# Attention-times-V stage reworked: plain fp32 V and turned probabilities, even and odd key tiles on two column halves, with new buffers and semaphores

A Trainium2 kernel in raw Bass, reviewed for correctness before it was run.

## The reference

~~~python
import numpy as np
import jax
import jax.numpy as jnp
def _softmax(x, axis=-1):
    return jax.nn.softmax(x, axis=axis)
def _gelu(x):
    return jax.nn.gelu(x, approximate=True)
def _silu(x):
    return jax.nn.silu(x)
def _sigmoid(x):
    return jax.nn.sigmoid(x)
def _layernorm(x, axis=-1, eps=1e-05):
    m = jnp.mean(x, axis=axis, keepdims=True)
    v = jnp.var(x, axis=axis, keepdims=True)
    return (x - m) / jnp.sqrt(v + eps)
def _scatter_add(tgt, idx, src, axis=0):
    return tgt.at[idx].add(src)
def _segment_sum(src, seg, n):
    return jax.ops.segment_sum(src, seg, n)
kernel_name = 'mk_seq_postln_d1_jaxref_r4_b59cee'
def setup_inputs(seed: int=0):
    np.random.seed(seed)
    _w = jnp.asarray
    def _L0_attn_setup():
        import jax, jax.numpy as jnp
        import numpy as np
        IN_FEATURES = 512
        HEAD_NUM = 64
        D = IN_FEATURES // HEAD_NUM
        SCALE = float(np.sqrt(D))
        key = jax.random.key(seed)
        ks = jax.random.split(key, 9)
        F = IN_FEATURES
        x = jax.random.normal(ks[0], (4, 256, F), dtype=jnp.float32)
        w = lambda k: jax.random.normal(k, (F, F), dtype=jnp.float32) * 0.02
        b = lambda k: jax.random.normal(k, (F,), dtype=jnp.float32) * 0.01
        return {'x': x, 'Wq': w(ks[1]), 'bq': b(ks[2]), 'Wk': w(ks[3]), 'bk': b(ks[4]), 'Wv': w(ks[5]), 'bv': b(ks[6]), 'Wo': w(ks[7]), 'bo': b(ks[8])}
    _L0_attn_in = _L0_attn_setup()
    def _L0_ffn_setup():
        import jax, jax.numpy as jnp
        import numpy as np
        TOPK = 6
        CAP = 256
        ROUTE_SCALE = 1.0
        key = jax.random.key(seed)
        k = jax.random.split(key, 6)
        B, T, C = (2, 512, 512)
        E, H, HS = (64, 64, 128)
        std = 0.01
        return {'x': jax.random.normal(k[0], (B, T, C), jnp.float32), 'w_gate': jax.random.normal(k[1], (C, E), jnp.float32) * std, 'w_shared_up': jax.random.normal(k[2], (C, 2 * HS), jnp.float32) * std, 'w_shared_down': jax.random.normal(k[3], (HS, C), jnp.float32) * std, 'w_up': jax.random.normal(k[4], (E, C, 2 * H), jnp.float32) * std, 'w_down': jax.random.normal(k[5], (E, H, C), jnp.float32) * std}
    _L0_ffn_in = _L0_ffn_setup()
    _d = {'L0_attn_x': _L0_attn_in['x'], 'L0_attn_Wq': _L0_attn_in['Wq'], 'L0_attn_bq': _L0_attn_in['bq'], 'L0_attn_Wk': _L0_attn_in['Wk'], 'L0_attn_bk': _L0_attn_in['bk'], 'L0_attn_Wv': _L0_attn_in['Wv'], 'L0_attn_bv': _L0_attn_in['bv'], 'L0_attn_Wo': _L0_attn_in['Wo'], 'L0_attn_bo': _L0_attn_in['bo'], 'L0_ffn_w_gate': _L0_ffn_in['w_gate'], 'L0_ffn_w_shared_up': _L0_ffn_in['w_shared_up'], 'L0_ffn_w_shared_down': _L0_ffn_in['w_shared_down'], 'L0_ffn_w_up': _L0_ffn_in['w_up'], 'L0_ffn_w_down': _L0_ffn_in['w_down']}
    _x0 = _d['L0_attn_x']
    _d['L0_attn_x'] = jax.random.normal(jax.random.fold_in(jax.random.key(seed), 1), (1, 2048, 512), dtype=_x0.dtype)
    del _x0
    return _d
def reference(L0_attn_x, L0_attn_Wq, L0_attn_bq, L0_attn_Wk, L0_attn_bk, L0_attn_Wv, L0_attn_bv, L0_attn_Wo, L0_attn_bo, L0_ffn_w_gate, L0_ffn_w_shared_up, L0_ffn_w_shared_down, L0_ffn_w_up, L0_ffn_w_down):
    def _L0_attn_ref(x, Wq, bq, Wk, bk, Wv, bv, Wo, bo):
        import jax, jax.numpy as jnp
        import numpy as np
        IN_FEATURES = 512
        HEAD_NUM = 64
        D = IN_FEATURES // HEAD_NUM
        SCALE = float(np.sqrt(D))
        B, S, F = x.shape
        d = D
        h = F // d
        q = x @ Wq + bq
        k = x @ Wk + bk
        v = x @ Wv + bv
        def to_heads(t):
            return t.reshape(B, S, d, h).transpose(0, 2, 1, 3)
        q, k, v = (to_heads(q), to_heads(k), to_heads(v))
        scores = jnp.einsum('bdsh,bdth->bdst', q, k) / SCALE
        weights = jax.nn.softmax(scores, axis=-1)
        feats = jnp.einsum('bdst,bdth->bdsh', weights, v)
        feats = feats.transpose(0, 2, 1, 3).reshape(B, S, F)
        return feats @ Wo + bo
    def _L0_ffn_ref(x, w_gate, w_shared_up, w_shared_down, w_up, w_down):
        import jax, jax.numpy as jnp
        import numpy as np
        TOPK = 6
        CAP = 256
        ROUTE_SCALE = 1.0
        B, T, C = x.shape
        E = w_gate.shape[1]
        x_flat = x.reshape(-1, C)
        N = x_flat.shape[0]
        su = x_flat @ w_shared_up
        y_s, g_s = jnp.split(su, 2, axis=-1)
        shared = jax.nn.silu(g_s) * y_s @ w_shared_down
        scores = jax.nn.sigmoid(x_flat @ w_gate)
        _, topk_idx = jax.lax.top_k(scores, TOPK)
        w = jnp.take_along_axis(scores, topk_idx, axis=-1)
        w = w / w.sum(-1, keepdims=True) * ROUTE_SCALE
        flat_e = topk_idx.reshape(-1)
        oh = jax.nn.one_hot(flat_e, E, dtype=jnp.int32)
        pos = jnp.take_along_axis(jnp.cumsum(oh, axis=0), flat_e[:, None], axis=1)[:, 0] - 1
        valid = pos < CAP
        pos_c = jnp.where(valid, pos, CAP - 1)
        token_ids = jnp.repeat(jnp.arange(N), TOPK)
        x_disp = jnp.zeros((E, CAP, C), x.dtype).at[flat_e, pos].set(x_flat[token_ids], mode='drop')
        up = jnp.einsum('ecd,edh->ech', x_disp, w_up)
        g_r, v_r = jnp.split(up, 2, axis=-1)
        h_r = jax.nn.silu(g_r) * v_r
        out_r = jnp.einsum('ech,ehd->ecd', h_r, w_down)
        y_ts = out_r[flat_e, pos_c]
        y_ts = jnp.where(valid[:, None], y_ts, 0.0)
        routed = (y_ts.reshape(N, TOPK, C) * w[:, :, None]).sum(axis=1)
        return (shared + routed).reshape(B, T, C)
    x = L0_attn_x
    x = _layernorm(x + _L0_attn_ref(x, L0_attn_Wq, L0_attn_bq, L0_attn_Wk, L0_attn_bk, L0_attn_Wv, L0_attn_bv, L0_attn_Wo, L0_attn_bo), axis=-1)
    x = _layernorm(x + _L0_ffn_ref(x, L0_ffn_w_gate, L0_ffn_w_shared_up, L0_ffn_w_shared_down, L0_ffn_w_up, L0_ffn_w_down), axis=-1)
    return x
_drawn_inputs = setup_inputs
def setup_inputs(seed=0):
    import zlib
    import numpy as np
    out = dict(_drawn_inputs(seed))
    spreads = {}
    factors = {'L0_attn_Wq': 8.0,
     'L0_attn_bq': 8.0,
     'L0_attn_Wk': 8.0,
     'L0_attn_bk': 8.0,
     'L0_attn_Wv': 7.693,
     'L0_attn_bv': 8.0,
     'L0_attn_Wo': 6.288,
     'L0_attn_bo': 5.907,
     'L0_ffn_w_gate': 8.0,
     'L0_ffn_w_shared_up': 8.0,
     'L0_ffn_w_shared_down': 8.0,
     'L0_ffn_w_up': 8.0,
     'L0_ffn_w_down': 8.0}
    for name, (base, spread) in spreads.items():
        noise = np.random.default_rng([zlib.crc32(name.encode()), seed]).standard_normal(out[name].shape)
        drawn = base * np.exp(spread * noise) if base else spread * noise
        out[name] = jnp.asarray(drawn.astype(out[name].dtype))
    for name, factor in factors.items():
        out[name] = (out[name] * factor).astype(out[name].dtype)
    return out
~~~

## The kernel before

This version passed the check below.

Parts that the change does not touch are left out, as marked.

~~~python
from contextlib import ExitStack
import numpy as np
import concourse.bass as bass
from concourse import mybir
F32 = mybir.dt.float32
F32R = mybir.dt.float32r
BF16 = mybir.dt.bfloat16
U32 = mybir.dt.uint32
ALU = mybir.AluOpType
ACT = mybir.ActivationFunctionType
AX = mybir.AxisListType
P = 128
BANK = 512
def ticks():
    now = [0]
    def to(n):
        while now[0] < n:
            now[0] += 1
            yield
    return to
def side_step(jobs):
    for job in jobs[:]:
        if next(job, "over") == "over":
            jobs.remove(job)
def build(nc, x, x_t, Wq, bq, Wk, bk, Wv, bv, Wo, bo, w_gate, w_sup, w_sdown, w_up, w_down, out):
    _, T, C = x.shape
    D = 64
    H = C // D
    SCALE = float(np.sqrt(8.0))
    E = w_gate.shape[2]
    HE = w_down.shape[1]
    HS = w_sdown.shape[0]
    KC = C // P
    TOPK, CAP, EPS = 6, 256, 1e-5
    NT = T // P
    QC = 256
    QT = QC // P
    NCH = T // QC
    HALF = T // 2
    KT4 = T // P // 4
    SKIP = 1 << 17
    WITH = C + TOPK
    CODE_E, CODE_0 = 1 << 14, 1 << 21
    ZW = WITH // 7
    ctx = ExitStack()
    with ctx:
        def sb(name, shape, dt=F32, stack=ctx):
            return stack.enter_context(nc.sbuf_tensor(name, shape, dt))
        def sem(name):
            return ctx.enter_context(nc.semaphore(name))
        def hbm(name, shape, dt=F32):
            return nc.dram_tensor(name, shape, dt).ap()
# ... lines 53 to 58 left out
        slots = [ctx.enter_context(nc.psum_tensor(f"slot{i}", [P, 2 * BANK], F32)) for i in range(3)]
        pv_acc = ctx.enter_context(nc.psum_tensor("pv_acc", [P, BANK], F32))
        misc = ctx.enter_context(nc.psum_tensor("misc", [P, BANK], F32))
# ... lines 62 to 79 left out
        q_hi = [sb("q_hi0", [P, 2 * BANK], F32R, early)]
        q_lo = [sb("q_lo0", [P, 2 * BANK], F32R, early)]
        q_hi.append(sb("q_hi1", [P, 2 * BANK], F32R, early))
        q_lo.append(sb("q_lo1", [P, 2 * BANK], F32R, early))
        x_lo = sb("x_lo", [P, NT, KC, P], F32R, early)
        early.close()
        v_pair = sb("v_pair", [P, NT, H, P], F32R, att)
        wo_sb = sb("wo_sb", [P, KC, C], F32, att)
        wg_sb = sb("wg_sb", [P, KC, E], F32, att)
        bo_all = sb("bo_all", [P, C], F32, att)
        before = sb("before", [P, P], BF16, att)
        ones_bf = sb("ones_bf", [P, P], BF16, att)
        iota_e = sb("iota_e", [P, E], F32, att)
        count_so_far = sb("count_so_far", [P, E], BF16, att)
        row_min = sb("row_min", [P, 2, QT, 2], F32, att)
        row_sum = sb("row_sum", [P, 2, QT, 2], F32, att)
        row_inv = sb("row_inv", [P, QT], F32, att)
        pro = ExitStack()
        x_hi = sb("x_hi", [P, NT, KC, P], F32R, pro)
        w_hi, w_lo = [None] * 2, [None] * 2
        w_hi[0], w_lo[0] = (sb(name, [P, KC, C], F32R, pro) for name in ("w_hi0", "w_lo0"))
        v_rows = ExitStack()
        v_gap = sb("v_gap", [P, 2, C], F32, v_rows)
        v_plain = [sb(f"v_plain{i}", [P, 2, C], F32, v_rows) for i in range(2)]
        v_rows.close()
        w_hi[1], w_lo[1] = (sb(name, [P, KC, C], F32R, pro) for name in ("w_hi1", "w_lo1"))
        bias_k = sb("bias_k", [P, KC], F32, pro)
        bias_q = sb("bias_q", [P, KC], F32, pro)
        pro.close()
        prob = sb("prob", [P, 2, QT, T], F32, att)
        p_hi = [sb(f"p_hi{i}", [P, 4, QC], F32R, att) for i in range(2)]
        p_lo = [sb(f"p_lo{i}", [P, 4, QC], F32R, att) for i in range(2)]
        q_stack = [sb(f"q_stack{i}", [P, 2, QC], F32R, att) for i in range(2)]
        acc = sb("acc", [P, QC], F32, att)
        moved = [sb("moved0", [P, QC], F32, att)]
        feats = [sb("feats0", [P, H // 2, QC], F32, att)]
        resid = [sb(f"resid{i}", [P, WITH], F32, att) for i in range(QT)]
        x1_t = sb("x1_t", [P, KC, P], F32, att)
# ... lines 118 to 142 left out
        NB, NY, NU, DEFER = 8, 4, 4, 3
# ... lines 144 to 170 left out
        NP, ND = 13 + DEFER, 6
# ... lines 172 to 179 left out
        LATE_ROWS = (0, 1, 3)
        NG, BY_PE = 7, 3
        got = [sb(f"got{i}", [P, TOPK, C]) for i in range(NG)]
        f_stats = hid[0][:, 0:12].rearrange("p (t n) -> p t n", t=2)
        f_mv = hid[0][:, 12:12 + 2 * NT].rearrange("p (t n) -> p t n", n=2)
        f_rstd, f_shift = (hid[0][:, 44 + i * NT:44 + (i + 1) * NT] for i in range(2))
        g_const, g_lo, g_vlo, g_join, g_bias, g_root, g_count = (sem(f"pool_{n}") for n in (
            "const", "p_lo", "v_lo", "join", "bias", "root", "count"))
        g_wlo, g_froot, v_uplo = sem("pool_up_lo"), sem("pool_final_root"), sem("dve_up_lo")
        p_k, p_q, p_v = (sem(f"pe_{n}") for n in ("k", "q", "v"))
        p_scores, p_turned, p_pv = (sem(f"pe_{n}") for n in ("scores", "turned", "pv"))
        p_proj, p_x1t, p_gate, p_rank = (sem(f"pe_{n}") for n in ("proj", "x1_turned", "gate", "rank"))
        p_flip, p_up, p_down = (sem(f"pe_{n}") for n in ("rows_turned", "up", "down"))
        a_xhi, a_whi, a_khi, a_qhi, a_vhi = (sem(f"act_{n}") for n in ("x_hi", "w_hi", "k_hi", "q_hi", "v_hi"))
        a_exp, a_phi, a_copy, a_acc = (sem(f"act_{n}") for n in ("exp", "p_hi", "p_copy", "acc"))
        a_x1t, a_score = sem("act_x1_turned"), sem("act_score")
        a_suphi, a_rhi, a_uphi, a_gate, a_y = (sem(f"act_{n}") for n in ("sup_hi", "rows_hi", "up_hi", "gate", "y"))
        v_xlo, v_wlo, v_klo, v_qlo, v_vadd, v_vlo = (sem(f"dve_{n}") for n in (
            "x_lo", "w_lo", "k_lo", "q_lo", "v_add", "v_lo"))
        v_min, v_lo, v_sum, v_inv = (sem(f"dve_{n}") for n in ("min", "p_lo", "sum", "inverse"))
        v_resid, v_norm = sem("dve_resid"), sem("dve_norm")
        v_meas, v_route = [sem(f"dve_measure{j}") for j in range(2)], [sem(f"dve_route{j}") for j in range(2)]
        v_suplo, v_rlo, v_gate, v_hid, v_base = (sem(f"dve_{n}") for n in (
            "sup_lo", "rows_lo", "gate", "hid", "base"))
        v_acc, v_fin, a_out = sem("dve_acc"), sem("dve_final"), sem("act_out")
        a_diag, p_comb, v_rowat, v_code = sem("act_diag"), sem("pe_combined"), sem("dve_row_at"), sem("dve_code")
# ... lines 206 to 215 left out
        SH = NT // 2 - DEFER
        NI = SH + E
# ... lines 218 to 227 left out
        STEPS, LAG = 4, 6
        LAST = NCH * H * STEPS
        NS = NT // 2
        V_LATE = 2
# ... lines 232 to 237 left out
        LEAD = 3
# ... lines 239 to 258 left out
        def wait_bank(e, take, bank):
# ... lines 260 to 262 left out
            if kind == "k":
                e.wait_ge(v_klo, 2 * n + 2)
            elif kind == "q":
                e.wait_ge(v_qlo, n + 1)
            elif kind == "v":
                e.wait_ge(v_vadd, n + 1)
            elif kind == "scores":
                e.wait_ge(v_min, n + 1)
            elif kind == "turn" and bank == 0:
                e.wait_ge(v_lo, lo_count(n, 0))
            elif kind == "turn" and n % 2:
                e.wait_ge(a_copy, n // 2 + 1)
            elif kind == "turn":
                e.wait_ge(v_lo, lo_count(n, 1))
            elif kind == "flip":
                e.wait_ge(v_rlo, n + 1)
            elif kind == "part":
                e.wait_ge(v_part, 2)
            elif kind == "up":
                e.wait_ge(v_hid, n + 1)
            elif n < SH or n >= NI:
                e.wait_ge(v_base, n + 1 if n < SH else n - E + 1)
            else:
                y_made(e, n - SH)
        def lo_count(r, half):
            return 3 * (r // 2) + (2 if r % 2 else half) + 1
        def low_by_dve(g):
            return g >= NU
        def low_made(e, g):
            if low_by_dve(g):
                e.wait_ge(v_uplo, g - NU + 1)
            else:
# ... lines 295 to 321 left out
        NZ, Z_EARLY = T * TOPK // (2 * P), 39
        bv_all = wo_sb[:, 0, :]
        AHEAD, K_ROUTE, END = NB - 1, 16, NCH - 1
        LAST_HEAD = NCH * H - 1
        wo_last = resid[QT][:, 0:C]
        P0, P1 = 22, 46
        def prologue_over(e):
            e.wait_ge(p_v, NS)
            e.wait_ge(v_vlo, NS)
            e.wait_ge(g_vlo, NS)
            e.wait_ge(a_vhi, 2 * NS)
            e.wait_ge(g_const, 5)
            e.wait_ge(d_once, 32)
            for g in range(2):
                e.wait_ge(d_qst[g], 32 * (H // 2))
        def constants_in(e):
            e.wait_ge(g_const, 5)
            e.wait_ge(d_once, 32)
        def attention_over(e):
            e.wait_ge(p_scores, LAST)
            e.wait_ge(p_pv, LAST)
        def head_out(e, m):
            if m % 2:
                e.wait_ge(d_feats, 16 * (m // 2 + 1))
            else:
                e.wait_ge(g_scaled, m + 1)
        def feats_of(c):
# ... lines 349 to 435 left out
        LAST_TILE, BESIDE, PIECES = NT - 1, NT - 4, 3
        FINAL = [range(t, t + 2) for t in range(0, BESIDE, 2)] + [range(t, t + 1) for t in range(BESIDE, NT)]
# ... lines 438 to 453 left out
        def sync(e):
# ... lines 455 to 613 left out
            for u in range(NT):
# ... lines 615 to 618 left out
                else:
                    for i in range(PIECES):
                        two = slice(2 * i, 2 * i + 2)
                        e.dma_start(got[u % NG][:, two, :], y_tiles[u][:, two, :]).then_inc(d_last[i], 16)
            e.wait_ge(d_o, 16 * NT)
            e.wait_ge(d_wo, 16)
            e.wait_ge(d_sup, 32)
        def gpsimd(e):
            e.memset(ident[:, :], 0.0).then_inc(g_const, 1)
            e.wait_ge(g_const, 1)
            e.affine_select(out=ident[:, :], in_=ident[:, :], compare_op=ALU.not_equal, fill=1.0, base=0,
                            pattern=[[-1, P]], channel_multiplier=1).then_inc(g_const, 1)
            e.memset(zeros[:, :], 0.0).then_inc(g_const, 1)
            e.memset(half_neg[:, :], -0.5)
            e.memset(count_so_far[:, :], 0.0)
            e.iota(iota_e[:, :], [[1, E]], base=0, channel_multiplier=0, allow_small_or_imprecise_dtypes=True)
            e.iota(code_row[:, :, :], [[P * TOPK, NT], [1, TOPK]], base=CODE_0, channel_multiplier=TOPK,
                   allow_small_or_imprecise_dtypes=True)
            e.iota(code_of[:, :], [[CODE_E, E]], base=CODE_0, channel_multiplier=0)
            e.memset(ones_bf[:, :], 1.0).then_inc(g_const, 1)
            e.wait_ge(g_const, 4)
            e.affine_select(out=before[:, :], in_=ones_bf[:, :], compare_op=ALU.is_gt, fill=0.0, base=0,
                            pattern=[[1, P]], channel_multiplier=-1).then_inc(g_const, 1)
            for g in range(NS):
                e.wait_ge(a_vhi, 2 * g + 2)
                src = v_plain[g % 2][:, 0, :].rearrange("p (h c) -> p h c", h=H)
                e.tensor_tensor(v_pair[:, 2 * g, :, D:P], src, v_pair[:, 2 * g, :, 0:D].bitcast(F32),
                                ALU.subtract).then_inc(g_vlo, 1)
            prologue_over(e)
            def bias_resid(c, j):
                e.wait_ge(d_resid[j], 16 * (c + 1))
                to = rows_of_chunk(c, j)
                e.tensor_tensor(to, to, bo_all[:, :], ALU.add).then_inc(g_bias, 1)
            def root(c, j):
                e.wait_ge(v_meas[j], 3 * c + 3)
                e.tensor_tensor(rstd[j][:, :], mean_var[j][:, 1:2], half_neg[:, :], ALU.pow).then_inc(g_root, 1)
            def count(c, j):
                e.wait_ge(p_rank, 2 * c + j + 1)
                e.tensor_tensor(count_so_far[:, :], count_so_far[:, :], routing_of(c, j).picked[:, :],
                                ALU.add).then_inc(g_count, 1)
            def scatter(c, j, k):
                if k == 0:
                    e.wait_ge(v_code, 2 * c + j + 1)
                e.indirect_dma_start(
                    disp_hbm, bass.IndirectOffsetOnAxis(scat[j][:, k:k + 1], 0), sent_of_chunk(c, j), None,
                    bounds_check=E * CAP - 1, oob_is_err=False).then_inc(d_scat[j], 16)
            def chunk_end(c):
                to = ticks()
                yield from to(18)
# ... lines 668 to 703 left out
                    yield from to((after(0, 0), after(0, 3))[j])
                    e.wait_ge(v_route[j], K_ROUTE * c + 12)
                    for k in range(TOPK):
                        scatter(c, j, k)
            jobs = []
            for s in range(LAST + LAG + 4):
                r = s - LAG
                if 0 <= r < LAST and r % 2:
                    m, u = divmod(r, STEPS)
                    e.wait_ge(a_copy, r // 2 + 1)
                    e.tensor_tensor(p_lo[1][:, 2:4, :], prob[:, m % 2, :, (4 * u + 2) * P:(4 * u + 4) * P],
                                    p_hi[1][:, 2:4, :].bitcast(F32), ALU.subtract).then_inc(g_lo, 1)
                side_step(jobs)
                mv, uv = divmod(s - LAG - 1, STEPS)
                if mv >= 0 and uv == STEPS - 1 and mv % H == H - 1 and mv // H < END:
                    jobs.append(chunk_end(mv // H))
                if s >= 38 and (s - 38) % 32 == 0 and (s - 38) // 32 < END:
                    bias_resid((s - 38) // 32, 0)
# ... lines 722 to 726 left out
                if mj >= 0 and uj == STEPS - 1 and mj < LAST_HEAD:
                    joined = moved[mj % 2][0:D, :]
                    e.wait_ge(a_acc, mj + 1)
                    e.wait_ge(d_moved, 16 * (mj + 1))
                    e.tensor_tensor(joined, acc[0:D, :], joined, ALU.add).then_inc(g_join, 1)
                    c, k = mj // H, (mj % H) // 2
                    if c >= 2:
                        e.wait_ge(p_proj, 2 * (c - 1))
                    e.wait_ge(g_join, mj + 1)
                    e.wait_ge(d_spread, 16 * (mj + 1))
                    e.tensor_tensor(
                        (joined if mj % 2 else feats_of(c)[0:D, k, :]).rearrange("d (j p) -> d j p", j=QT),
                        joined.rearrange("d (j p) -> d j p", j=QT),
                        inv_all[mj % 2][0:D, :].rearrange("d (p j) -> d j p", j=QT), ALU.mult).then_inc(g_scaled, 1)
                side_step(jobs)
            while jobs:
# ... lines 743 to 779 left out
        def scalar(e):
            def split_weights(i):
                m, ks = w_piece(i)
                e.wait_ge(d_w[i], 16)
                if m == 2:
                    e.wait_ge(p_k, 8)
                e.activation(w_hi[m % 2][:, ks, :], w_raw[m][:, ks, :], ACT.Copy).then_inc(a_whi, 1)
            def split_x(i):
                g, ks = x_piece(i)
                e.wait_ge(d_x[i], 16)
                e.activation(x_hi[:, 4 * g:4 * g + 4, ks, :].rearrange("p t k q -> p k t q"),
                             x_raw[g][:, ks, :].rearrange("p k (t q) -> p k t q", t=4), ACT.Copy).then_inc(a_xhi, 1)
            for i in range(KC):
                split_weights(i)
# ... lines 794 to 796 left out
            for n in range(8):
                g, pair = divmod(n, H // 2)
                e.wait_ge(p_k, n + 1)
                if n == 3:
                    e.wait_ge(v_xlo, KC + 3)
                for odd in range(2):
                    hi = slice(odd * D, (odd + 1) * D)
                    e.activation(k_stack[hi, 2 * pair + odd, g * 2 * BANK:(g + 1) * 2 * BANK],
                                 slot_of_take("k", n)[hi, :], ACT.Identity,
                                 bias=bias_k[hi, pair:pair + 1]).then_inc(a_khi, 1)
                if n < 2:
                    split_x(KC + 1 + n)
# ... lines 809 to 811 left out
            for n in range(8):
                pair, g = divmod(n, 2)
                e.wait_ge(p_q, n + 1)
                if n >= 2:
                    e.wait_ge(d_qst[g], 32 * pair)
                e.activation(q_hi[g][:, :], slot_of_take("q", n)[:, :], ACT.Identity,
                             bias=bias_q[:, pair:pair + 1]).then_inc(a_qhi, 1)
            for g in range(NS):
                e.wait_ge(v_vadd, g + 1)
                if g == 2:
                    for i in range(2):
                        e.wait_ge(d_qst[i], 32 * (H // 2))
                for t in range(2):
                    e.activation(v_pair[:, 2 * g + t, :, 0:D],
                                 v_plain[g % 2][:, t, :].rearrange("p (h c) -> p h c", h=H),
                                 ACT.Copy).then_inc(a_vhi, 1)
            constants_in(e)
            def flip_x1(c, j):
                e.wait_ge(p_x1t, 2 * c + j + 1)
                if j and c < END:
                    e.wait_ge(v_route[0], K_ROUTE * c + 9)
                elif c and not j:
                    e.wait_ge(v_route[1], K_ROUTE * (c - 1) + 9)
                e.activation(routing_of(c, j).x1_t[:, :, :], bank_of(c, j)[:, :].rearrange("p (k q) -> p k q", k=KC),
                             ACT.Copy).then_inc(a_x1t, 1)
            def raise_score(c, j):
                e.wait_ge(p_gate, 2 * c + j + 1)
                e.activation(routing_of(c, j).score[:, :], bank_of(c, j)[:, 0:E], ACT.Exp,
                             scale=-1.0).then_inc(a_score, 1)
            def chunk_end(c):
                to = ticks()
                yield from to(P0 + 2)
# ... lines 844 to 860 left out
            jobs = []
            for s in range(LAST + LAG + 4):
                r = s - LAG
                m, u = divmod(r, STEPS)
                mj, uj = divmod(r - 2, STEPS)
                if mj >= 0 and uj == STEPS - 1:
                    e.wait_ge(p_pv, STEPS * (mj + 1))
                    if mj:
                        e.wait_ge(g_join, mj)
                    e.activation(acc[:, :], pv_acc[:, 0:QC], ACT.Copy).then_inc(a_acc, 1)
                if 0 <= r < LAST:
                    view = slot_of_take("turn", r)[:, :].rearrange("p (t q) -> p t q", t=4)
                    b = u % 2
                    if r >= 2:
                        e.wait_ge(p_pv, r - 1)
                    for half in range(2):
                        two = slice(2 * half, 2 * half + 2)
                        e.wait_ge(p_turned, 2 * r + half + 1)
                        e.activation(p_hi[b][:, two, :], view[:, two, :], ACT.Copy).then_inc(a_phi, 1)
                    if u % 2:
                        e.activation(prob[:, m % 2, :, (4 * u + 2) * P:(4 * u + 4) * P], view[:, 2:4, :],
                                     ACT.Copy).then_inc(a_copy, 1)
                side_step(jobs)
                mv, uv = divmod(s - LAG - 1, STEPS)
                if mv >= 0 and uv == STEPS - 1 and mv % H == H - 1 and mv // H < END:
                    jobs.append(chunk_end(mv // H))
                if s == LAST + 4:
                    e.wait_ge(d_sup, 32)
                    head_used(e, H - 1)
                    e.activation(sup_hi[:, :, :], sup_w[:, :, :], ACT.Copy).then_inc(a_suphi, 1)
                if 3 <= s < LAST + 3:
                    me, ue = divmod(s - 3, STEPS)
                    half, j = divmod(ue, QT)
                    e.wait_ge(v_min, 4 * me + 2 + j + 1)
                    keys = prob[:, me % 2, j, half * HALF:(half + 1) * HALF]
                    e.activation(keys, keys, ACT.Exp, bias=row_min[:, me % 2, j, 1:2], scale=-1.0,
                                 accum_out=row_sum[:, me % 2, j, half:half + 1]).then_inc(a_exp, 1)
                side_step(jobs)
            attention_over(e)
            jobs = [last_end(END)]
            side_step(jobs)
            for n in range(-LEAD, NI + 1):
                for f in flips_at(n):
# ... lines 904 to 906 left out
                    e.activation(rows_hi[f % LEAD][:, :, :],
                                 slot_of_take("flip", f)[:, :].rearrange("p (k q) -> p k q", k=KC),
                                 ACT.Copy).then_inc(a_rhi, 1)
                for g in split_at(n):
                    e.wait_ge(d_up[g // 2 % NP], 16 * (g // 2 // NP + 1))
                    if g >= NU:
                        e.wait_ge(p_up, SH + g - NU + 1)
                    e.activation(up_hi[g % NU][:, :, :], up_w(g), ACT.Copy).then_inc(a_uphi, 1)
                side_step(jobs)
                i = n + 1
# ... lines 917 to 978 left out
        def vector(e):
            def split_weights(i):
                m, ks = w_piece(i)
                e.wait_ge(a_whi, i + 1)
                e.tensor_tensor(w_lo[m % 2][:, ks, :], w_raw[m][:, ks, :], w_hi[m % 2][:, ks, :].bitcast(F32),
                                ALU.subtract).then_inc(v_wlo, 1)
            def split_x(i):
                g, ks = x_piece(i)
                four = slice(4 * g, 4 * g + 4)
                e.wait_ge(a_xhi, i + 1)
                e.tensor_tensor(x_lo[:, four, ks, :].rearrange("p t k q -> p k t q"),
                                x_raw[g][:, ks, :].rearrange("p k (t q) -> p k t q", t=4),
                                x_hi[:, four, ks, :].bitcast(F32).rearrange("p t k q -> p k t q"),
                                ALU.subtract).then_inc(v_xlo, 1)
            for i in range(KC):
                split_weights(i)
# ... lines 995 to 997 left out
            for n in range(8):
                g, pair = divmod(n, H // 2)
                tok = slice(g * 2 * BANK, (g + 1) * 2 * BANK)
                for odd in range(2):
                    h, hi, lo = 2 * pair + odd, slice(odd * D, (odd + 1) * D), slice((1 - odd) * D, (2 - odd) * D)
                    e.wait_ge(a_khi, 2 * n + odd + 1)
                    e.scalar_tensor_tensor(
                        out=k_stack[lo, h, tok], in0=slot_of_take("k", n)[hi, :], scalar=bias_k[hi, pair:pair + 1],
                        in1=k_stack[hi, h, tok].bitcast(F32), op0=ALU.add, op1=ALU.subtract).then_inc(v_klo, 1)
                if n < 2:
                    split_x(KC + 1 + n)
# ... lines 1009 to 1011 left out
            for n in range(8):
                pair, g = divmod(n, 2)
                e.wait_ge(a_qhi, n + 1)
                e.scalar_tensor_tensor(
                    out=q_lo[g][:, :], in0=slot_of_take("q", n)[:, :], scalar=bias_q[:, pair:pair + 1],
                    in1=q_hi[g][:, :].bitcast(F32), op0=ALU.add, op1=ALU.subtract).then_inc(v_qlo, 1)
            e.wait_ge(d_bv, 16)
            def add_v(g):
                e.wait_ge(p_v, g + 1)
                if g >= 2:
                    e.wait_ge(v_vlo, g - 1)
                    e.wait_ge(g_vlo, g - 1)
                e.tensor_tensor(v_plain[g % 2][:, :, :],
                                slot_of_take("v", g)[:, :].rearrange("p (t n) -> p t n", t=2),
                                bv_all.unsqueeze(1).to_broadcast([P, 2, C]), ALU.add).then_inc(v_vadd, 1)
            def low_v(g):
                e.wait_ge(a_vhi, 2 * g + 2)
                e.tensor_tensor(v_pair[:, 2 * g + 1, :, D:P],
                                v_plain[g % 2][:, 1, :].rearrange("p (h c) -> p h c", h=H),
                                v_pair[:, 2 * g + 1, :, 0:D].bitcast(F32), ALU.subtract).then_inc(v_vlo, 1)
            for g in range(NS - V_LATE):
                add_v(g)
                if g < NS - V_LATE - 1:
                    low_v(g)
            constants_in(e)
            def add_resid(c, j):
                e.wait_ge(p_proj, 2 * c + j + 1)
                e.wait_ge(g_bias, 2 * c + j + 1)
                to = rows_of_chunk(c, j)
                e.tensor_tensor(to, bank_of(c, j)[:, :], to, ALU.add).then_inc(v_resid, 1)
            def add_part(j):
                bank = slot_of_take("part", 0)[:, 0:C] if j else misc[:, :]
                e.wait_ge(p_part, j + 1)
                e.wait_ge(g_bias, 2 * END + j + 1)
                to = rows_of_chunk(END, j)
                e.tensor_tensor(to, bank, to, ALU.add).then_inc(v_part, 1)
            def add_last(j):
                e.wait_ge(p_proj, 2 * END + j + 1)
                e.wait_ge(v_part, j + 1)
                e.wait_ge(v_inv, NCH * H)
                to = rows_of_chunk(END, j)
                e.scalar_tensor_tensor(out=to, in0=pv_acc[:, :], scalar=row_inv[:, j:j + 1], in1=to, op0=ALU.mult,
# ... lines 1054 to 1061 left out
            def normalize(c, j):
                e.wait_ge(g_root, 2 * c + j + 1)
                to = rows_of_chunk(c, j)
                e.tensor_scalar(to, to, mean_var[j][:, 0:1], rstd[j][:, 0:1],
                                ALU.subtract, ALU.mult).then_inc(v_norm, 1)
            def score_experts(c, j):
                own, done, at = routing_of(c, j), v_route[j], K_ROUTE * c
# ... lines 1069 to 1138 left out
            def last_end(c):
# ... lines 1140 to 1157 left out
                for j in range(2):
                    for part in (sum_top, share, keep_weights):
                        part(c, j)
            def chunk_end(c):
                to = ticks()
                yield from to(14)
# ... lines 1164 to 1181 left out
            jobs = []
            for s in range(LAST + LAG + 4):
                side_step(jobs)
                r = s - LAG
                m, u = divmod(r, STEPS)
                if 0 <= r < LAST:
                    b = u % 2
                    view = slot_of_take("turn", r)[:, :].rearrange("p (t q) -> p t q", t=4)
                    for half in range(2 - u % 2):
                        two = slice(2 * half, 2 * half + 2)
                        e.wait_ge(a_phi, 2 * r + half + 1)
                        e.tensor_tensor(p_lo[b][:, two, :], view[:, two, :], p_hi[b][:, two, :].bitcast(F32),
                                        ALU.subtract).then_inc(v_lo, 1)
                mv, uv = divmod(s - LAG - 1, STEPS)
                if mv >= 0 and uv == STEPS - 1 and mv % H == H - 1 and mv // H < END:
                    jobs.append(chunk_end(mv // H))
                if s == LAST + 5:
                    e.wait_ge(a_suphi, 1)
                    e.tensor_tensor(sup_lo[:, :, :], sup_w[:, :, :], sup_hi[:, :, :].bitcast(F32),
                                    ALU.subtract).then_inc(v_suplo, 1)
                if s < LAST:
                    ms, us = divmod(s, STEPS)
                    half, j = divmod(us, QT)
                    e.wait_ge(p_scores, s + 1)
                    if ms >= 2:
                        e.wait_ge(p_turned, 2 * ((ms - 2) * 4 + 2 * half + 1) + 2)
                        e.wait_ge(g_lo, ((ms - 2) * 4 + 2 * half + 1) // 2 + 1)
                    if half:
                        e.wait_ge(v_min, s - 1)
                    first = row_min[:, ms % 2, j, 0:1] if half else 3.0e38
                    e.tensor_scalar(
                        prob[:, ms % 2, j, half * HALF:(half + 1) * HALF], slot_of_take("scores", s)[:, :],
                        -1.0 / SCALE, first, ALU.mult, ALU.min,
                        accum_out=row_min[:, ms % 2, j, half:half + 1]).then_inc(v_min, 1)
                if s < V_LATE:
                    low_v(NS - V_LATE - 1 + s)
                    add_v(NS - V_LATE + s)
                elif s == V_LATE + 1:
                    low_v(NS - 1)
                if 0 <= r < LAST and u == 1:
                    e.wait_ge(a_exp, 4 * m + 4)
                    if m:
                        e.wait_ge(d_inv, 16 * m)
                    e.tensor_tensor(row_inv[:, :], row_sum[:, m % 2, :, 0], row_sum[:, m % 2, :, 1],
                                    ALU.add).then_inc(v_sum, 1)
                    e.wait_ge(v_sum, m + 1)
                    e.reciprocal(row_inv[:, :], row_inv[:, :]).then_inc(v_inv, 1)
                side_step(jobs)
            def add_base(n):
# ... lines 1231 to 1240 left out
            for n in range(-LEAD, NI + 1):
                for f in flips_at(n):
                    e.wait_ge(a_rhi, f + 1)
                    e.tensor_tensor(rows_lo[f % LEAD][:, :, :],
                                    slot_of_take("flip", f)[:, :].rearrange("p (k q) -> p k q", k=KC),
                                    rows_hi[f % LEAD][:, :, :].bitcast(F32), ALU.subtract).then_inc(v_rlo, 1)
                    if f < SH or (f - SH) % 2 == 0:
                        continue
# ... lines 1249 to 1253 left out
                    e.tensor_reduce(row_at[:, 4 * pair:4 * pair + 4],
                                    hit[pair % 2][:, :, :, :].rearrange("p i t k -> p (i t) k"), AX.X,
                                    ALU.min).then_inc(v_rowat, 1)
                side_step(jobs)
                i = n + 1
# ... lines 1259 to 1330 left out
        def tensor(e):
# ... lines 1332 to 1468 left out
            for s in range(LAST + LAG + 4):
                r = s - LAG
                m, u = divmod(r, STEPS)
                if 0 <= r < LAST:
                    view = slot_of_take("turn", r)[:, :].rearrange("p (t q) -> p t q", t=4)
                    wait_bank(e, ("turn", r), 0)
                    wait_bank(e, ("turn", r), 1)
                    e.wait_ge(a_exp, 4 * m + 2 * (u // 2) + 2)
                    for t in range(4):
                        for j in range(QT):
                            made = e.transpose(view[:, t, j * P:(j + 1) * P],
                                               prob[:, m % 2, j, (4 * u + t) * P:(4 * u + t + 1) * P], ident[:, :])
                        if t % 2:
                            made.then_inc(p_turned, 1)
                if s < LAST:
                    ms, us = divmod(s, STEPS)
                    half, j = divmod(us, QT)
                    slot, qs = slot_of_take("scores", s), q_stack[ms % 2]
                    e.wait_ge(d_q[ms % 2], 32 * (ms // 2 + 1))
                    for n in range(2):
                        wait_bank(e, ("scores", s), n)
                        keys = slice(half * HALF + n * BANK, half * HALF + (n + 1) * BANK)
                        for part in range(2):
                            made = e.matmul(slot[:, n * BANK:(n + 1) * BANK], qs[:, part, j * P:(j + 1) * P],
                                            k_stack[:, ms % H, keys], start=part == 0, stop=part == 1)
                    made.then_inc(p_scores, 1)
                    if s < V_LATE:
                        make_v(NS - V_LATE + s)
                side_step(jobs)
                if s == LAST + 5:
                    project_pairs(0)
                rv = s - LAG - 1
                mv, uv = divmod(rv, STEPS)
                if rv >= 0 and rv < LAST:
                    b = uv % 2
                    if rv == 0:
                        e.wait_ge(a_vhi, 2 * NS)
                        e.wait_ge(v_vlo, NS)
                        e.wait_ge(g_vlo, NS)
                    if uv == 0 and mv:
                        e.wait_ge(a_acc, mv)
                    for t in range(4):
                        if t % 2 == 0:
                            e.wait_ge(a_phi, 2 * rv + t // 2 + 1)
                            if uv % 2 and t == 2:
                                e.wait_ge(g_lo, rv // 2 + 1)
                            else:
                                e.wait_ge(v_lo, lo_count(rv, t // 2))
                        kt = 4 * uv + t
                        for part, src in enumerate((p_hi[b], p_lo[b])):
                            made = e.matmul(pv_acc[:, 0:QC], v_pair[:, kt, mv % H, :], src[:, t, :],
                                            start=kt == 0 and part == 0, stop=kt == NT - 1 and part == 1)
                    made.then_inc(p_pv, 1)
                    if uv == STEPS - 1 and mv % H == H - 1 and mv // H < END:
                        jobs.append(chunk_end(mv // H))
                side_step(jobs)
            def flip(f):
                view = slot_of_take("flip", f)[:, :].rearrange("p (k t q) -> p k t q", k=KC, t=2)
                if f == SH - 1:
                    e.wait_ge(v_norm, NT)
                else:
                    rows_in(e, f)
                wait_bank(e, ("flip", f), 0)
                wait_bank(e, ("flip", f), 1)
                for k in range(KC):
                    for t in range(2):
                        made = e.transpose(view[:, k, t, :], rows[rows_of_item(f)][:, t, k * P:(k + 1) * P], ident[:, :])
                made.then_inc(p_flip, 1)
            def rows_split(b):
                return [lambda k: rows_hi[b][:, k, :], lambda k: rows_lo[b][:, k, :]]
# ... lines 1539 to 1625 left out
_INS = ["L0_attn_x", "L0_attn_Wq", "L0_attn_bq", "L0_attn_Wk", "L0_attn_bk", "L0_attn_Wv", "L0_attn_bv",
        "L0_attn_Wo", "L0_attn_bo", "L0_ffn_w_gate", "L0_ffn_w_shared_up", "L0_ffn_w_shared_down",
        "L0_ffn_w_up", "L0_ffn_w_down"]
_BLOCKED = ["L0_attn_Wq", "L0_attn_Wk", "L0_attn_Wv", "L0_attn_Wo", "L0_ffn_w_gate", "L0_ffn_w_shared_up",
            "L0_ffn_w_up"]
_OUTS = [((1, 2048, 512), "float32")]
def kernel(**inputs):
# ... lines 1633 to 1638 left out
    def pass_in(name, a):
        a = np.ascontiguousarray(a)
        arrays[name] = a
        args.append(nc.dram_tensor(name, a.shape, mybir.dt.from_np(a.dtype), kind="ExternalInput").ap())
# ... lines 1643 to 1653 left out
    for i, (shape, dtype) in enumerate(_OUTS):
        dt = mybir.dt.from_np(np.dtype(dtype))
        args.append(nc.dram_tensor(f"out_{i}", shape, dt, kind="ExternalOutput").ap())
# ... lines 1657 to 1660 left out
~~~

## The change

The change removes the high/low float32r split of V and of the transposed probabilities, and multiplies them in plain fp32. Even key tiles accumulate in partitions 0:64 of `pv_acc` and odd key tiles in 64:128, so the existing move-and-join step still adds the two halves. ScalarE evacuates the first bank of each turned slot and VectorE the second, into a double-buffered set `p_t` of four tiles per head. Pool loses its share of the splitting, and the PV matmuls run once per two steps, right after the second turn.

~~~diff
--- before.py
+++ after.py
@@ -82,9 +82,11 @@
         q_hi.append(sb("q_hi1", [P, 2 * BANK], F32R, early))
         q_lo.append(sb("q_lo1", [P, 2 * BANK], F32R, early))
         x_lo = sb("x_lo", [P, NT, KC, P], F32R, early)
         early.close()
-        v_pair = sb("v_pair", [P, NT, H, P], F32R, att)
+        v_all = sb("v_all", [P, NT, C], F32, att)
+        p_over_x = [sb(f"p_t1{u}", [P, 4, QC], F32, att) for u in range(4)]
+        sb("unused", [P, 4 * BANK * 2], F32, att)
         wo_sb = sb("wo_sb", [P, KC, C], F32, att)
         wg_sb = sb("wg_sb", [P, KC, E], F32, att)
         bo_all = sb("bo_all", [P, C], F32, att)
         before = sb("before", [P, P], BF16, att)
@@ -97,19 +99,14 @@
         pro = ExitStack()
         x_hi = sb("x_hi", [P, NT, KC, P], F32R, pro)
         w_hi, w_lo = [None] * 2, [None] * 2
         w_hi[0], w_lo[0] = (sb(name, [P, KC, C], F32R, pro) for name in ("w_hi0", "w_lo0"))
-        v_rows = ExitStack()
-        v_gap = sb("v_gap", [P, 2, C], F32, v_rows)
-        v_plain = [sb(f"v_plain{i}", [P, 2, C], F32, v_rows) for i in range(2)]
-        v_rows.close()
         w_hi[1], w_lo[1] = (sb(name, [P, KC, C], F32R, pro) for name in ("w_hi1", "w_lo1"))
         bias_k = sb("bias_k", [P, KC], F32, pro)
         bias_q = sb("bias_q", [P, KC], F32, pro)
         pro.close()
         prob = sb("prob", [P, 2, QT, T], F32, att)
-        p_hi = [sb(f"p_hi{i}", [P, 4, QC], F32R, att) for i in range(2)]
-        p_lo = [sb(f"p_lo{i}", [P, 4, QC], F32R, att) for i in range(2)]
+        p_t = [[sb(f"p_t0{u}", [P, 4, QC], F32, att) for u in range(4)], p_over_x]
         q_stack = [sb(f"q_stack{i}", [P, 2, QC], F32R, att) for i in range(2)]
         acc = sb("acc", [P, QC], F32, att)
         moved = [sb("moved0", [P, QC], F32, att)]
         feats = [sb("feats0", [P, H // 2, QC], F32, att)]
@@ -182,22 +179,21 @@
         got = [sb(f"got{i}", [P, TOPK, C]) for i in range(NG)]
         f_stats = hid[0][:, 0:12].rearrange("p (t n) -> p t n", t=2)
         f_mv = hid[0][:, 12:12 + 2 * NT].rearrange("p (t n) -> p t n", n=2)
         f_rstd, f_shift = (hid[0][:, 44 + i * NT:44 + (i + 1) * NT] for i in range(2))
-        g_const, g_lo, g_vlo, g_join, g_bias, g_root, g_count = (sem(f"pool_{n}") for n in (
-            "const", "p_lo", "v_lo", "join", "bias", "root", "count"))
+        g_const, g_join, g_bias, g_root, g_count = (sem(f"pool_{n}") for n in (
+            "const", "join", "bias", "root", "count"))
         g_wlo, g_froot, v_uplo = sem("pool_up_lo"), sem("pool_final_root"), sem("dve_up_lo")
         p_k, p_q, p_v = (sem(f"pe_{n}") for n in ("k", "q", "v"))
         p_scores, p_turned, p_pv = (sem(f"pe_{n}") for n in ("scores", "turned", "pv"))
         p_proj, p_x1t, p_gate, p_rank = (sem(f"pe_{n}") for n in ("proj", "x1_turned", "gate", "rank"))
         p_flip, p_up, p_down = (sem(f"pe_{n}") for n in ("rows_turned", "up", "down"))
-        a_xhi, a_whi, a_khi, a_qhi, a_vhi = (sem(f"act_{n}") for n in ("x_hi", "w_hi", "k_hi", "q_hi", "v_hi"))
-        a_exp, a_phi, a_copy, a_acc = (sem(f"act_{n}") for n in ("exp", "p_hi", "p_copy", "acc"))
+        a_xhi, a_whi, a_khi, a_qhi = (sem(f"act_{n}") for n in ("x_hi", "w_hi", "k_hi", "q_hi"))
+        a_exp, a_pt, a_acc = (sem(f"act_{n}") for n in ("exp", "p_turned", "acc"))
         a_x1t, a_score = sem("act_x1_turned"), sem("act_score")
         a_suphi, a_rhi, a_uphi, a_gate, a_y = (sem(f"act_{n}") for n in ("sup_hi", "rows_hi", "up_hi", "gate", "y"))
-        v_xlo, v_wlo, v_klo, v_qlo, v_vadd, v_vlo = (sem(f"dve_{n}") for n in (
-            "x_lo", "w_lo", "k_lo", "q_lo", "v_add", "v_lo"))
-        v_min, v_lo, v_sum, v_inv = (sem(f"dve_{n}") for n in ("min", "p_lo", "sum", "inverse"))
+        v_xlo, v_wlo, v_klo, v_qlo, v_vadd = (sem(f"dve_{n}") for n in ("x_lo", "w_lo", "k_lo", "q_lo", "v_add"))
+        v_min, v_pt, v_sum, v_inv = (sem(f"dve_{n}") for n in ("min", "p_turned", "sum", "inverse"))
         v_resid, v_norm = sem("dve_resid"), sem("dve_norm")
         v_meas, v_route = [sem(f"dve_measure{j}") for j in range(2)], [sem(f"dve_route{j}") for j in range(2)]
         v_suplo, v_rlo, v_gate, v_hid, v_base = (sem(f"dve_{n}") for n in (
             "sup_lo", "rows_lo", "gate", "hid", "base"))
@@ -267,14 +263,10 @@
             elif kind == "v":
                 e.wait_ge(v_vadd, n + 1)
             elif kind == "scores":
                 e.wait_ge(v_min, n + 1)
-            elif kind == "turn" and bank == 0:
-                e.wait_ge(v_lo, lo_count(n, 0))
-            elif kind == "turn" and n % 2:
-                e.wait_ge(a_copy, n // 2 + 1)
             elif kind == "turn":
-                e.wait_ge(v_lo, lo_count(n, 1))
+                e.wait_ge((a_pt, v_pt)[bank], n + 1)
             elif kind == "flip":
                 e.wait_ge(v_rlo, n + 1)
             elif kind == "part":
                 e.wait_ge(v_part, 2)
@@ -283,10 +275,8 @@
             elif n < SH or n >= NI:
                 e.wait_ge(v_base, n + 1 if n < SH else n - E + 1)
             else:
                 y_made(e, n - SH)
-        def lo_count(r, half):
-            return 3 * (r // 2) + (2 if r % 2 else half) + 1
         def low_by_dve(g):
             return g >= NU
         def low_made(e, g):
             if low_by_dve(g):
@@ -326,11 +316,9 @@
         wo_last = resid[QT][:, 0:C]
         P0, P1 = 22, 46
         def prologue_over(e):
             e.wait_ge(p_v, NS)
-            e.wait_ge(v_vlo, NS)
-            e.wait_ge(g_vlo, NS)
-            e.wait_ge(a_vhi, 2 * NS)
+            e.wait_ge(v_vadd, NS)
             e.wait_ge(g_const, 5)
             e.wait_ge(d_once, 32)
             for g in range(2):
                 e.wait_ge(d_qst[g], 32 * (H // 2))
@@ -338,9 +326,9 @@
             e.wait_ge(g_const, 5)
             e.wait_ge(d_once, 32)
         def attention_over(e):
             e.wait_ge(p_scores, LAST)
-            e.wait_ge(p_pv, LAST)
+            e.wait_ge(p_pv, NCH * H)
         def head_out(e, m):
             if m % 2:
                 e.wait_ge(d_feats, 16 * (m // 2 + 1))
             else:
@@ -638,13 +626,8 @@
             e.memset(ones_bf[:, :], 1.0).then_inc(g_const, 1)
             e.wait_ge(g_const, 4)
             e.affine_select(out=before[:, :], in_=ones_bf[:, :], compare_op=ALU.is_gt, fill=0.0, base=0,
                             pattern=[[1, P]], channel_multiplier=-1).then_inc(g_const, 1)
-            for g in range(NS):
-                e.wait_ge(a_vhi, 2 * g + 2)
-                src = v_plain[g % 2][:, 0, :].rearrange("p (h c) -> p h c", h=H)
-                e.tensor_tensor(v_pair[:, 2 * g, :, D:P], src, v_pair[:, 2 * g, :, 0:D].bitcast(F32),
-                                ALU.subtract).then_inc(g_vlo, 1)
             prologue_over(e)
             def bias_resid(c, j):
                 e.wait_ge(d_resid[j], 16 * (c + 1))
                 to = rows_of_chunk(c, j)
@@ -706,14 +689,8 @@
                     for k in range(TOPK):
                         scatter(c, j, k)
             jobs = []
             for s in range(LAST + LAG + 4):
-                r = s - LAG
-                if 0 <= r < LAST and r % 2:
-                    m, u = divmod(r, STEPS)
-                    e.wait_ge(a_copy, r // 2 + 1)
-                    e.tensor_tensor(p_lo[1][:, 2:4, :], prob[:, m % 2, :, (4 * u + 2) * P:(4 * u + 4) * P],
-                                    p_hi[1][:, 2:4, :].bitcast(F32), ALU.subtract).then_inc(g_lo, 1)
                 side_step(jobs)
                 mv, uv = divmod(s - LAG - 1, STEPS)
                 if mv >= 0 and uv == STEPS - 1 and mv % H == H - 1 and mv // H < END:
                     jobs.append(chunk_end(mv // H))
@@ -815,17 +792,8 @@
                 if n >= 2:
                     e.wait_ge(d_qst[g], 32 * pair)
                 e.activation(q_hi[g][:, :], slot_of_take("q", n)[:, :], ACT.Identity,
                              bias=bias_q[:, pair:pair + 1]).then_inc(a_qhi, 1)
-            for g in range(NS):
-                e.wait_ge(v_vadd, g + 1)
-                if g == 2:
-                    for i in range(2):
-                        e.wait_ge(d_qst[i], 32 * (H // 2))
-                for t in range(2):
-                    e.activation(v_pair[:, 2 * g + t, :, 0:D],
-                                 v_plain[g % 2][:, t, :].rearrange("p (h c) -> p h c", h=H),
-                                 ACT.Copy).then_inc(a_vhi, 1)
             constants_in(e)
             def flip_x1(c, j):
                 e.wait_ge(p_x1t, 2 * c + j + 1)
                 if j and c < END:
@@ -863,24 +831,18 @@
                 r = s - LAG
                 m, u = divmod(r, STEPS)
                 mj, uj = divmod(r - 2, STEPS)
                 if mj >= 0 and uj == STEPS - 1:
-                    e.wait_ge(p_pv, STEPS * (mj + 1))
+                    e.wait_ge(p_pv, mj + 1)
                     if mj:
                         e.wait_ge(g_join, mj)
                     e.activation(acc[:, :], pv_acc[:, 0:QC], ACT.Copy).then_inc(a_acc, 1)
                 if 0 <= r < LAST:
                     view = slot_of_take("turn", r)[:, :].rearrange("p (t q) -> p t q", t=4)
-                    b = u % 2
-                    if r >= 2:
-                        e.wait_ge(p_pv, r - 1)
-                    for half in range(2):
-                        two = slice(2 * half, 2 * half + 2)
-                        e.wait_ge(p_turned, 2 * r + half + 1)
-                        e.activation(p_hi[b][:, two, :], view[:, two, :], ACT.Copy).then_inc(a_phi, 1)
-                    if u % 2:
-                        e.activation(prob[:, m % 2, :, (4 * u + 2) * P:(4 * u + 4) * P], view[:, 2:4, :],
-                                     ACT.Copy).then_inc(a_copy, 1)
+                    if m >= 2:
+                        e.wait_ge(p_pv, m - 1)
+                    e.wait_ge(p_turned, 2 * r + 1)
+                    e.activation(p_t[m % 2][u][:, 0:2, :], view[:, 0:2, :], ACT.Copy).then_inc(a_pt, 1)
                 side_step(jobs)
                 mv, uv = divmod(s - LAG - 1, STEPS)
                 if mv >= 0 and uv == STEPS - 1 and mv % H == H - 1 and mv // H < END:
                     jobs.append(chunk_end(mv // H))
@@ -1017,23 +979,16 @@
                     in1=q_hi[g][:, :].bitcast(F32), op0=ALU.add, op1=ALU.subtract).then_inc(v_qlo, 1)
             e.wait_ge(d_bv, 16)
             def add_v(g):
                 e.wait_ge(p_v, g + 1)
-                if g >= 2:
-                    e.wait_ge(v_vlo, g - 1)
-                    e.wait_ge(g_vlo, g - 1)
-                e.tensor_tensor(v_plain[g % 2][:, :, :],
+                if g == NS // 2:
+                    for i in range(2):
+                        e.wait_ge(d_qst[i], 32 * (H // 2))
+                e.tensor_tensor(v_all[:, 2 * g:2 * g + 2, :],
                                 slot_of_take("v", g)[:, :].rearrange("p (t n) -> p t n", t=2),
                                 bv_all.unsqueeze(1).to_broadcast([P, 2, C]), ALU.add).then_inc(v_vadd, 1)
-            def low_v(g):
-                e.wait_ge(a_vhi, 2 * g + 2)
-                e.tensor_tensor(v_pair[:, 2 * g + 1, :, D:P],
-                                v_plain[g % 2][:, 1, :].rearrange("p (h c) -> p h c", h=H),
-                                v_pair[:, 2 * g + 1, :, 0:D].bitcast(F32), ALU.subtract).then_inc(v_vlo, 1)
             for g in range(NS - V_LATE):
                 add_v(g)
-                if g < NS - V_LATE - 1:
-                    low_v(g)
             constants_in(e)
             def add_resid(c, j):
                 e.wait_ge(p_proj, 2 * c + j + 1)
                 e.wait_ge(g_bias, 2 * c + j + 1)
@@ -1184,15 +1139,13 @@
                 side_step(jobs)
                 r = s - LAG
                 m, u = divmod(r, STEPS)
                 if 0 <= r < LAST:
-                    b = u % 2
                     view = slot_of_take("turn", r)[:, :].rearrange("p (t q) -> p t q", t=4)
-                    for half in range(2 - u % 2):
-                        two = slice(2 * half, 2 * half + 2)
-                        e.wait_ge(a_phi, 2 * r + half + 1)
-                        e.tensor_tensor(p_lo[b][:, two, :], view[:, two, :], p_hi[b][:, two, :].bitcast(F32),
-                                        ALU.subtract).then_inc(v_lo, 1)
+                    if m >= 2:
+                        e.wait_ge(p_pv, m - 1)
+                    e.wait_ge(p_turned, 2 * r + 2)
+                    e.tensor_copy(p_t[m % 2][u][:, 2:4, :], view[:, 2:4, :]).then_inc(v_pt, 1)
                 mv, uv = divmod(s - LAG - 1, STEPS)
                 if mv >= 0 and uv == STEPS - 1 and mv % H == H - 1 and mv // H < END:
                     jobs.append(chunk_end(mv // H))
                 if s == LAST + 5:
@@ -1204,21 +1157,17 @@
                     half, j = divmod(us, QT)
                     e.wait_ge(p_scores, s + 1)
                     if ms >= 2:
                         e.wait_ge(p_turned, 2 * ((ms - 2) * 4 + 2 * half + 1) + 2)
-                        e.wait_ge(g_lo, ((ms - 2) * 4 + 2 * half + 1) // 2 + 1)
                     if half:
                         e.wait_ge(v_min, s - 1)
                     first = row_min[:, ms % 2, j, 0:1] if half else 3.0e38
                     e.tensor_scalar(
                         prob[:, ms % 2, j, half * HALF:(half + 1) * HALF], slot_of_take("scores", s)[:, :],
                         -1.0 / SCALE, first, ALU.mult, ALU.min,
                         accum_out=row_min[:, ms % 2, j, half:half + 1]).then_inc(v_min, 1)
                 if s < V_LATE:
-                    low_v(NS - V_LATE - 1 + s)
                     add_v(NS - V_LATE + s)
-                elif s == V_LATE + 1:
-                    low_v(NS - 1)
                 if 0 <= r < LAST and u == 1:
                     e.wait_ge(a_exp, 4 * m + 4)
                     if m:
                         e.wait_ge(d_inv, 16 * m)
@@ -1496,32 +1445,26 @@
                         make_v(NS - V_LATE + s)
                 side_step(jobs)
                 if s == LAST + 5:
                     project_pairs(0)
-                rv = s - LAG - 1
-                mv, uv = divmod(rv, STEPS)
-                if rv >= 0 and rv < LAST:
-                    b = uv % 2
-                    if rv == 0:
-                        e.wait_ge(a_vhi, 2 * NS)
-                        e.wait_ge(v_vlo, NS)
-                        e.wait_ge(g_vlo, NS)
-                    if uv == 0 and mv:
-                        e.wait_ge(a_acc, mv)
-                    for t in range(4):
-                        if t % 2 == 0:
-                            e.wait_ge(a_phi, 2 * rv + t // 2 + 1)
-                            if uv % 2 and t == 2:
-                                e.wait_ge(g_lo, rv // 2 + 1)
-                            else:
-                                e.wait_ge(v_lo, lo_count(rv, t // 2))
-                        kt = 4 * uv + t
-                        for part, src in enumerate((p_hi[b], p_lo[b])):
-                            made = e.matmul(pv_acc[:, 0:QC], v_pair[:, kt, mv % H, :], src[:, t, :],
-                                            start=kt == 0 and part == 0, stop=kt == NT - 1 and part == 1)
-                    made.then_inc(p_pv, 1)
-                    if uv == STEPS - 1 and mv % H == H - 1 and mv // H < END:
-                        jobs.append(chunk_end(mv // H))
+                if 0 <= r < LAST and u % 2:
+                    if r == 1:
+                        e.wait_ge(v_vadd, NS)
+                    elif u == 1:
+                        e.wait_ge(a_acc, m)
+                    for kt in range(4 * u - 4, 4 * u + 4):
+                        if kt % 4 == 0:
+                            e.wait_ge(a_pt, STEPS * m + kt // 4 + 1)
+                        elif kt % 4 == 2:
+                            e.wait_ge(v_pt, STEPS * m + kt // 4 + 1)
+                        half = slice(kt % 2 * D, (kt % 2 + 1) * D)
+                        made = e.matmul(pv_acc[half, 0:QC], v_all[:, kt, m % H * D:(m % H + 1) * D],
+                                        p_t[m % 2][kt // 4][:, kt % 4, :], start=kt < 2, stop=kt >= NT - 2)
+                    if u == STEPS - 1:
+                        made.then_inc(p_pv, 1)
+                mv, uv = divmod(s - LAG - 1, STEPS)
+                if mv >= 0 and uv == STEPS - 1 and mv % H == H - 1 and mv // H < END:
+                    jobs.append(chunk_end(mv // H))
                 side_step(jobs)
             def flip(f):
                 view = slot_of_take("flip", f)[:, :].rearrange("p (k t q) -> p k t q", k=KC, t=2)
                 if f == SH - 1:
~~~

## The check

The check is the build for the chip, then a run in the instruction-level simulator with its race detector on. The run must end, and the outputs must be finite and agree with the reference within bounds. The ways it can end:

A. it passes
B. a data race: two accesses to the same memory (SBUF, PSUM or DRAM) that nothing orders, a PSUM bank conflict among them
C. a semaphore race: a wait that different increments can meet, or an increment or clear that is not ordered with a wait and can change what the wait sees
D. deadlock or hang: instructions wait on each other for ever, whether the build finds the cycle, the simulator stops, or the run times out
E. NaN or inf turns up in an output or on the way
F. wrong values: finite, but they differ from the reference by more than the check allows
G. a read of memory that was never written or still holds another tile's data, or an access out of bounds
H. the build refuses the kernel: no space, an operand or instruction that the hardware rules do not allow, or a check of the builder such as low-precision accumulation
I. the chip stops the program with an error

## The review, before the run

**SBUF layout.** The old `v_pair` took 16·8·128·4 = 65536 bytes per partition. Now `v_all` takes 32768, the four `p_over_x` tiles 16384 and `unused` 16384, so the sum is the same. `p_t[0]` is 4·4096, equal to the old `p_hi` plus `p_lo`. Every later address is unchanged. The removed `v_rows` fitted under `w_hi1`/`w_lo1`, so the peak is unchanged too.

**Overlays.**
- The old wait at `g == 2` puts the q buffers 16384 bytes in. At 4096 bytes per group the new wait `if g == NS // 2` is the same address.
- By that placement `p_over_x` covers `x_lo` tiles 0–7. The late `make_v(6)` and `make_v(7)` read tiles 12–15, which lie under `unused`.
- `p_t[0]` covers `w_hi0`/`w_lo0`, which hold Wv. Its first write waits on `p_turned` from step 6, after the late V matmuls in PE order.
- VectorE has already waited for `a_qhi` 8 and `p_v`.

**`p_t` reuse.** ScalarE writes `[:, 0:2]` and VectorE `[:, 2:4]`, so they are disjoint. For `m >= 2` both wait `p_pv >= m - 1`, which means head m−2 is finished. PE reads after `a_pt` and `v_pt` reach `STEPS*m + kt//4 + 1`, and each rises once per r.

**Counts.** `p_pv` now rises once per head: 64 = `NCH * H`, as `attention_over` waits. The accumulator copy waits `mj + 1`. `p_turned` gives 2r+1 for bank 0 and 2r+2 for bank 1, matching the two readers. `wait_bank` for a turn uses `(a_pt, v_pt)[bank]`, one reader per bank, so no two engines share a bank.

**`prob` and the row statistics.** Nothing writes turned data back into `prob` and Pool no longer reads it, so `p_turned` alone covers the rewrite. `row_min` and `row_sum` stay ordered through `a_exp` and `v_min`.

**PSUM accumulation.** `start=kt < 2` opens two groups in one bank, at partitions 0:64 and 64:128. The Trainium skill's page "PSUM — Partial Sum Buffer" says a start clears the written-bits per bank and 32-partition quadrant, and that groups in different quadrants are independent. Tile 1 therefore does not clear tile 0's bits. Tiles 14 and 15 close the groups. The next head waits `a_acc >= m` before it starts.

**Column tiling.** Outputs start at partitions 0 and 64 with M = 64 and K = 128, and all operands are F32. The skill's "TensorE: Matmul & The Clock Gate" takes the column tile from the output's start partition, and 64 is allowed. A build rule against fp32 here remains a small risk.

**Deadlock.** PV in step s now needs the evacuations of the same step. Those wait only for turns and, for `m >= 2`, for the PV of head m−2, all of which PE issued before this PV. ScalarE's accumulator copy at r = 4m+1 needs `p_pv` m, issued at r = 4m−1, and Pool's join of head m−2. A cycle could come from a job tick that waits for a later PE tick; the job start ticks in view (14, 18, `P0 + 2`) do not suggest one. The `d_qst` wait in `add_v(4)` was already implied by the old chain through `v_vlo` and `a_vhi`.

**Constants on PE.** Dropping `g_vlo` on PE is harmless. VectorE passes `constants_in` before its first `v_min`, and PE waits on `v_min`.

**Values.** Summing even and odd halves equals the old hi+lo sum downstream, since the join only adds halves. The last head also feeds both halves of `acc` onward. fp32 is no less accurate than the split. Both halves are fully written before ScalarE reads `pv_acc[:, 0:QC]`.

**Least trust.** `g_lo` used to hold VectorE and PE within a few steps of Pool. Buffers Pool reads (`inv_all`, `picked`, `scat`) might have leaned on that edge in code not shown. `g_bias`, `g_root`, `g_join`, `g_scaled` and `g_count` still tie Pool to the others in every head or chunk, so a lost edge is possible but not indicated.

A 67%, B 11%, C 2%, D 6%, E 1%, F 4%, G 2%, H 6%, I 1%.

Forecast: A.

## The result

The version passed the check. It also gave the right result on a Trainium2 chip.

## Why

**Two accumulation groups in `pv_acc`.** Even key tiles write partitions 0:64 and odd ones 64:128, through `half = slice(kt % 2 * D, (kt % 2 + 1) * D)`. `start=kt < 2` opens one group in each half, and `stop=kt >= NT - 2` closes each. The Trainium skill's page "PSUM — Partial Sum Buffer" says that a first matmul clears written-bits only in the quadrants it writes. Tile 1 therefore leaves tile 0's sum alone.

Had `start` stayed `kt == 0`, on a chip, from the second head on, tile 1 would have found bits set by the previous head and added onto that head's sum. Had both groups shared one half, the start at tile 1 would there have dropped tile 0. Neither was run.

**From one head to the next.** PE begins a head's sums at r = 4m+1, after `e.wait_ge(a_acc, m)`. ScalarE makes that copy at its own r = 4m+1, before the turn copy of that trip. The copy waits for `p_pv` m, which PE issued at r = 4m−1. The holder is earlier in PE's order each time, so these waits alone make no cycle. The copy also waits for Pool's `g_join`, and the run ended, so that wait was met too.

**Counts of `p_pv`.** It now rises once per head, at `u == STEPS - 1`. `NCH * H` is 8·8 = 64, which is what `attention_over` waits for. Left at `LAST`, which is 256, that wait would never be met. Left without `if u == STEPS - 1`, the semaphore would rise twice per head, and the accumulator copy could start on a half-finished sum.

**The turned tiles.** ScalarE takes `view[:, 0:2, :]` and VectorE `view[:, 2:4, :]`. Each part is 2·256 = 512 fp32 values, one whole bank, so the two engines read different banks of the slot. `p_turned` is 2r+1 after the first bank and 2r+2 after the second, as the two waits ask. `(a_pt, v_pt)[bank]` holds the next user of that slot until the right reader is done.

PE reads after `STEPS * m + kt // 4 + 1`. At u = 1 this reaches 4m+2, which the evacuations of r = 4m+1 supply. Rewriting is held by `e.wait_ge(p_pv, m - 1)`, which means that head m−2, the last user of the same `p_t`, is finished.

**Overwriting `prob`.** VectorE still waits for `p_turned` of head `ms - 2`, up to key tile 7 or 15 according to `half`. That suffices because Pool's subtraction, the last non-PE reader of `prob` after the turn, is gone, and so is ScalarE's write-back. Had Pool's subtraction stayed with every `g_lo` wait gone, no wait in the lines shown would order its read before the rewrite; this was not run.

**The layout.** `v_all`, `p_over_x` and `unused` take 32768 + 16384 + 16384 = 65536 bytes per partition, the size of the old `v_pair`. If the q buffers lie 16384 bytes in, as the old wait at `g == 2` suggests, `x_lo` fills the second 32768 bytes. `unused` then does real work: without it `wo_sb`, whose first row is `bv_all`, and Pool's early constants would move onto `x_lo` while it is still needed. This was not run. The new wait at `g == NS // 2`, 4·4096 bytes, guards the same address as before.

**Numbers.** The join adds `acc[0:D, :]` and the moved half. Formerly these were the high and low parts of V; now they are the even and odd keys. Both add up to the same product, and the check confirms it within its bounds.

**Not settled.** `g_lo` used to tie Pool to VectorE and PE every few steps. The passing run found no access that still needed that edge, but does not show which lines replace it. Which buffers sat under the first 16384 bytes of `v_all` is not settled either. Nothing above shows whether the change made the kernel faster.

## On a chip

A simulator pass leaves open whether the chip's timing and its written-bits agree with the simulator's; here the chip also gave the right result, which fits the skill page's measurement that groups in different quadrants of one bank are independent. That page also says that a mistake with these bits gives wrong numbers and no error, so the comparison with the reference is the part that counts. Nothing shown says how many chip runs were made or how fast they were.

## The review in hindsight

The forecast was right. The step that decided it was to tie dropped semaphores to the accesses they had guarded: "Nothing writes turned data back into `prob` and Pool no longer reads it, so `p_turned` alone covers the rewrite." With the new `p_pv` count and the quadrant argument for `start=kt < 2`, that closed the likeliest faults.

The layout step was also sound. It used the old wait at `g == 2` to place the q buffers, and found the new wait at the same byte address.

One argument stopped short. The review counted `unused` into the sum and placed it under the late `x_lo` tiles, but did not say what it keeps off `x_lo`, namely early-written buffers such as `bv_all` that by that placement would otherwise slide onto it. The review named the lost `g_lo` edge, in code left out, as what it trusted least, which fits the 11% for a data race.

## What to carry to other kernels

When a change removes a semaphore, list the accesses it ordered and show for each that it is gone or that another wait covers it. When a semaphore's increments become rarer, recount every wait on it, the final one included. When two accumulation groups are open in one PSUM bank, check that they lie in different quadrants and that each has its own start, or, in a shared quadrant, that only the first matmul issued there has a start and the groups use disjoint columns, or, on trn2, that a VectorE memset first sets the region to 0 and no matmul has a start. When a large buffer shrinks, add up bytes to see whether buffers written early slide onto data still in use.
